# Window-routed attention, MLP and feature-gated deformable convolution over sixteen images

A Trainium2 kernel in raw Bass, and a series of changes to it. Each change is traced through the code, then its result is given.

For each of 16 images the kernel computes q, k and v in seven bands, routes each of 49 windows to its top four, and runs attention, an MLP and a feature gate. It then applies a deformable convolution over 28 tiles of two image rows each. The PE does the matmuls into PSUM, ACT and DVE evacuate and transform them, Pool builds row weights and a gather fallback for far samples (`general`), and SP issues most loads and stores. Each engine has its own program, and counted semaphores order the engines against each other, with thresholds that `cnt` scales per image. Within one engine, `drain` separates dependent instructions, and rotating buffers such as `xb`, `hats`, `wy` and `pxy` are refilled behind counts of their last readers.

## The inputs

The reference program's inputs, by name, type and shape:

~~~text
x: float32 [16, 128, 56, 56]
L0_conv_pos_w: float32 [128, 1, 3, 3]
L0_conv_pos_b: float32 [128]
L0_conv_ln1_g: float32 [128]
L0_conv_ln1_b: float32 [128]
L0_conv_qkv_w: float32 [128, 384]
L0_conv_qkv_b: float32 [384]
L0_conv_lepe_w: float32 [128, 1, 5, 5]
L0_conv_lepe_b: float32 [128]
L0_conv_wo_w: float32 [128, 128]
L0_conv_wo_b: float32 [128]
L0_conv_ln2_g: float32 [128]
L0_conv_ln2_b: float32 [128]
L0_conv_mlp_w1: float32 [128, 384]
L0_conv_mlp_b1: float32 [384]
L0_conv_mlp_w2: float32 [384, 128]
L0_conv_mlp_b2: float32 [128]
L1_conv_feat_s: float32 [2, 128, 64, 64]
L1_conv_w_atten: float32 [128, 128]
L1_conv_w_fsm: float32 [128, 128]
L1_conv_w_off: float32 [128, 256]
L1_conv_w_offmask: float32 [216, 128, 3, 3]
L1_conv_b_offmask: float32 [216]
L1_conv_w_dcn: float32 [128, 128, 3, 3]
L1_conv_b_dcn: float32 [128]
~~~

## The kernel

This version passes the check below. Parts that the changes do not touch are left out, as marked.

~~~python
from contextlib import ExitStack
import numpy as np
import concourse.bass as bass
from concourse import mybir
F32 = mybir.dt.float32
U32 = mybir.dt.uint32
ALU = mybir.AluOpType
ACT = mybir.ActivationFunctionType
AX = mybir.AxisListType
B, C, H, W = 16, 128, 56, 56
NIMG = B
PIX = H * W
HEADS, HD, NWIN, WS, TOPK = 4, 32, 7, 8, 4
P2, W2 = NWIN * NWIN, WS * WS
BAND = WS * W
NB = NWIN
HID = 3
SCALE = float(C) ** -0.5
SH, SW = 64, 64
G, KK, CG = 8, 9, 16
S = G * KK
XP = 64
NT = H // 2
TP = 2 * XP
WR = 5
SPLIT = True
CP = 4
CPG = 3
Q = CPG * 3
NS = 2 * CP
GP = CP * CPG
GS = 2 * GP
NG = 3
MID = (WR - 1) / 2.0
OFW = (H + 2) * XP + 2
PADX, PADR = W + 2, H + 2
FXR = H + 6
MROWS = PADX * G * PADR
MAGIC = 12582912.0
LOWEST = -80.0
ORDER = [(s // KK, s % KK) for s in range(S)]
NSL = NT * Q
OM, PXT, VT, WD, WYH = 0, 2, (3, 4, 6), 7, 2
PXS, BC = 5, (6, 6, 8)
# ... lines 45 to 47 left out
SWIN = 3
BSL = NWIN * SWIN
# ... lines 50 to 52 left out
NKV = 4
NOSB = 8
KV_USES = [len(range(s, P2, NKV)) for s in range(NKV)]
PIECE = (0, 0, 1, 1, 2, 2, 2)
PIECES = ((0, 2), (2, 4), (4, 7))
FXP = ((2, 16), (16, 31), (31, 45), (45, 60))
FXT = tuple(-(-max(a - 7, 0) // 2) for a, _ in FXP)
FXF = tuple((b - 1) // 2 + 1 for _, b in FXP)
CONSTS = {}
def const_layout():
    at = 0
    for name, n in (("ident", 128), ("fold", 64), ("mean", 128), ("centre", 128), ("posadd", 3 * S), ("kyrow", S),
                    ("gidx", S), ("ibase", B), ("rows", WR), ("xneg", 1), ("mid", 1), ("valid", 1), ("eps", 1),
                    ("wres", 4 * H), ("wbat", 2 * B)):
        CONSTS[name] = (at, n)
        at += n
    return at
NCONST = const_layout()
def resize_matrix(n_in, n_out):
    inv = np.float32(n_in / n_out)
    kscale = max(inv, np.float32(1.0))
    at = (np.arange(n_out, dtype=np.float32) + np.float32(0.5)) * inv - np.float32(0.5)
    x = np.abs(at[None, :] - np.arange(n_in, dtype=np.float32)[:, None]) / kscale
    w = np.maximum(np.float32(0), np.float32(1) - x)
    return (w / w.sum(0, keepdims=True)).astype(np.float32)
def constants():
    c = np.zeros((128, NCONST), np.float32)
    def put(name, v):
        a, n = CONSTS[name]
        c[:, a:a + n] = v
    p = np.arange(128)
    half, x = p // XP, p % XP
    k = np.array([k for _, k in ORDER])
    g = np.array([g for g, _ in ORDER])
    put("ident", np.eye(128))
    put("fold", np.concatenate([np.eye(64), np.eye(64)], 0))
    put("mean", 1.0 / C)
    put("centre", np.eye(128) - 1.0 / C)
    dy = np.broadcast_to((2 + half * (not SPLIT))[:, None], (128, S))
    put("posadd", np.concatenate([dy, x[:, None] + (k % 3 - 1)[None], np.zeros((128, S))], 1))
    put("kyrow", (k // 3 - 3)[None] + (half if SPLIT else 0 * half)[:, None])
    put("gidx", (PADR * G + g * PADR + 1)[None])
    put("ibase", (np.arange(B) * MROWS)[None])
    put("rows", np.arange(WR)[None])
    put("xneg", -x[:, None])
    put("mid", -MID)
    put("valid", (x < W)[:, None])
    put("eps", 1e-6)
    m = resize_matrix(SH, H)
    wres = np.zeros((4, H), np.float32)
    for y in range(H):
        for t in range(4):
# ... lines 105 to 111 left out
def build(nc, a, out):
    fmap = nc.dram_tensor("map_columns", (NIMG * MROWS, CG), F32, kind="Internal").ap()
    fm5 = fmap.rearrange("(i x g r) c -> i x g r c", x=PADX, g=G, r=PADR)
    fup = nc.dram_tensor("feat_up", (NIMG, C, PIX), F32, kind="Internal").ap()
    qd = nc.dram_tensor("q_windows", (P2, C, W2), F32, kind="Internal").ap()
    kd = nc.dram_tensor("k_windows", (P2, C, W2), F32, kind="Internal").ap()
    vd = nc.dram_tensor("v_windows", (P2, W2, C), F32, kind="Internal").ap()
    xdd = nc.dram_tensor("x_after_mlp", (NIMG, C, PIX), F32, kind="Internal").ap()
    pxd = nc.dram_tensor("sample_columns", (4, S, TP), F32, kind="Internal").ap()
    with ExitStack() as ctx:
        def sb(name, shape, dt=F32, c=ctx):
            return c.enter_context(nc.sbuf_tensor(name, shape, dt))
        def sem(name):
            return ctx.enter_context(nc.semaphore(name))
        hb = [ctx.enter_context(nc.psum_tensor(f"windows{n}", [128, 2, 512], F32)) for n in range(2)]
        bs, bv_, bm, bp = [ctx.enter_context(nc.psum_tensor(n, [128, 512], F32))
# ... lines 128 to 130 left out
        def const(name):
            at, n = CONSTS[name]
            return cst[:, at:at + n] if at < nmain else csu[:, at - nmain:at - nmain + n]
# ... lines 134 to 157 left out
        padd = sb("padd", [128, 3 * S])
        def col(n):
            return cols[:, n:n + 1]
        xpad = sb("xpad", [128, H + 4, W + 4])
# ... lines 162 to 295 left out
        block = ctx.enter_context(nc.Block())
        def hold(eng, name):
            eng.sem_inc(s_hold[name], 1)
        def image(i):
            return i if isinstance(i, int) else i[0] if i[1] == 0 else i[0] + i[1]
        def after(i, n):
            return i + n if isinstance(i, int) else (i[0], i[1] + n)
        def cnt(i, each, n):
            return i * each + n if isinstance(i, int) else i[0] * each + (i[1] * each + n)
        def wait(eng, s, n):
            if not (isinstance(n, int) and n <= 0):
                eng.wait_ge(s, n)
        def band(t, b):
            return t[:, b * BAND:(b + 1) * BAND]
        def rows_of(b):
            return lambda t: t.rearrange("p (r w c) -> p r w c", r=WS, c=WS)
        def win(t):
            return t.rearrange("p (w r c) -> p r w c", w=NWIN, c=WS)
        def tile_of(di, xi, t):
            return (di, t) if t < NT else (xi, t - NT)
        def upto(i, t):
            n = cnt(i, NT, t)
            return min(n, NIMG * NT) if isinstance(n, int) else n
        def qkv_step(n):
            m = n - Q0
            if 0 <= m < NB * QS and m % QS in STEP:
                return m // QS, STEP.index(m % QS)
            return None, None
        def post_step(n):
            m = n - P0
            if 0 <= m < NB * BSL and m % BSL <= 9:
                return m // BSL, m % BSL
            return None, None
        def offset_step(n):
            m = n - O0
            if 0 <= m < 2 * NB:
                return m // 2, m % 2
            return None, None
# ... lines 334 to 342 left out
        def conv_rows(t):
            return lambda k: (2 * t + k // 3) * XP + k % 3
        @block.sync
        def _(sp):
# ... lines 347 to 354 left out
            def map_store(i, s, n):
                sp.wait_ge(s_up, n + 1)
                sp.dma_start(fup[bass.ds(i, 1)].rearrange("a p n -> p (a n)"), fdense[s][:]).then_inc(s_fup[s], 16)
                for e in range(2):
                    sp.wait_ge(s_tev[e], n * 7 + 7)
                sp.dma_start(fm5[bass.ds(i, 1), 1:1 + W].rearrange("i x g r c -> (i x) (g r c)"),
                             fst[s][:].rearrange("p g r c -> p (g r c)")).then_inc(s_tst[s], 16)
# ... lines 362 to 375 left out
            for dst, src in loads:
                sp.dma_start(dst, src).then_inc(s_w, 16)
            def load_x(i):
                sp.dma_start(xpad[:, 2:2 + H, 2:2 + W], a["x"][bass.ds(image(i), 1)].rearrange(
                    "a p (h w) -> p (a h) w", w=W)).then_inc(s_xin, 16)
            def qkv_stores(i, b):
                w0 = b * NWIN
                sp.wait_ge(s_q, cnt(i, NB, b + 1))
                sp.dma_start(qd[w0:w0 + NWIN].rearrange("w p n -> p w n"),
                             qb[b % 2][:].rearrange("p (w n) -> p w n", w=NWIN)).then_inc(s_qst[b % 2], 16)
                sp.wait_ge(s_k, cnt(i, NB, b + 1))
                sp.dma_start(kd[w0:w0 + NWIN].rearrange("w p n -> p w n"),
                             kb[b % 2][:].rearrange("p (w n) -> p w n", w=NWIN)).then_inc(s_kst[b % 2], 16)
                sp.wait_ge(s_v, cnt(i, NB, b + 1))
                sp.dma_start(vd[w0:w0 + NWIN].rearrange("w n c -> n w c"), vb[:]).then_inc(s_vst, 16)
            def select(i):
                sp.wait_ge(s_ix, cnt(i, 1, 1))
                sp.dma_start(sel[:], ix8[0:P2, 0:TOPK]).then_inc(s_sel, 16)
                for s in range(2):
                    n = (NB + 1 - s) // 2
                    sp.wait_ge(s_qst[s], cnt(i, 16 * n, 16 * n))
                    hold(sp, "sp")
                    sp.wait_ge(s_kst[s], cnt(i, 16 * n, 16 * n))
                    hold(sp, "sp")
                sp.wait_ge(s_vst, cnt(i, 16 * NB, 16 * NB))
            def queries(i, b, part):
                j0, j1 = ((0, 4), (4, NWIN))[part]
                if b:
                    sp.wait_ge(s_sc, cnt(i, P2, (b - 1) * NWIN + j1))
                for h in range(HEADS):
                    sp.dma_start(qbd[h * HD:(h + 1) * HD, j0:j1, h, :],
                                 qd[b * NWIN + j0:b * NWIN + j1, h * HD:(h + 1) * HD].rearrange("w p n -> p w n")
                                 ).then_inc(s_qbd[part], 16)
            def keys_values(i, w):
                s = w % NKV
                if w >= NKV:
                    sp.wait_ge(s_pv, cnt(i, P2, w - NKV + 1))
                hold(sp, "sp")
                for m in range(TOPK):
                    v = sp.value_load(sel[0:1, w * TOPK + m:w * TOPK + m + 1], min_val=0, max_val=P2 - 1)
                    sp.dma_start(ksel[s][:, m * W2:(m + 1) * W2],
                                 kd[bass.ds(v, 1)].rearrange("a p n -> p (a n)")).then_inc(s_kv[s], 16)
                    sp.dma_start(vsel[s][(m % 2) * 64:(m % 2) * 64 + 64, m // 2, :],
                                 vd[bass.ds(v, 1)].rearrange("a n c -> n (a c)")).then_inc(s_kv[s], 16)
            def feat_up_band(i, b):
                sp.wait_ge(s_xm, cnt(i, NB, NB))
                if b >= 2:
                    sp.wait_ge(s_p6, cnt(i, NB, b - 1))
                hold(sp, "sp")
                sp.dma_start(ub[b % 2], fup[bass.ds(image(i), 1), :, b * BAND:(b + 1) * BAND].rearrange(
                    "a p n -> p (a n)")).then_inc(s_ub[b % 2], 16)
            def x_slot(i, n):
                if n == 0 and i == 0:
                    load_x(0)
                b, k = qkv_step(n - QS)
                if k == 0:
                    qkv_stores(i, b)
                if n == R0 + 1:
                    select(i)
                    for part in range(2):
                        queries(i, 0, part)
                    sp.wait_ge(s_sel, cnt(i, 16, 16))
                for w in range(P2):
                    if n == max(A0 + SWIN * (w - 2), R0 + 1):
                        keys_values(i, w)
                for b in range(1, NB):
                    for part, j in enumerate((3, 6)):
                        if n == A0 + SWIN * ((b - 1) * NWIN + j) + 1:
                            queries(i, b, part)
                b, k = post_step(n)
                if k == 9:
                    sp.wait_ge(s_xm, cnt(i, NB, b + 1))
                    hold(sp, "sp")
                    sp.dma_start(xdd[bass.ds(image(i), 1), :, b * BAND:(b + 1) * BAND].rearrange("a p n -> p (a n)"),
                                 band(xw, b)).then_inc(s_xst, 16)
                if n == P0 + 6 * BSL + 2:
                    sp.wait_ge(s_ol, cnt(i, NB, NB))
                    hold(sp, "sp")
                    load_x(after(i, 1))
                for b in range(NB):
                    if n == (O0 - 2 if b < 2 else O0 + 2 * (b - 2) + 2):
                        feat_up_band(i, b)
            def map_piece(i, p, done):
                wait(sp, s_win, done)
                hold(sp, "sp")
                r0, r1 = FXP[p]
                for h in range(2):
                    sp.dma_start(fx[XP * h:XP * h + W, :, r0:r1, :].rearrange("p g r c -> p g (r c)"),
                                 fm5[bass.ds(image(i), 1), 1:1 + W, :, r0 - 2:r1 - 2, :].rearrange(
                                     "a x g r c -> (a x) g (r c)")).then_inc(s_fx[p], 16)
            def load_tile(i, t):
                sp.wait_ge(s_xst, cnt(i, 16 * NB, 16 * NB))
                hold(sp, "sp")
                wait(sp, s_ost[t % 4], cnt(i, 16 * NT // 4, 16 * (t // 4)))
                hold(sp, "sp")
                sp.dma_start(xb[t % 4][:].rearrange("p h w -> p (h w)"),
                             xdd[bass.ds(image(i), 1), :, 2 * t * W:2 * (t + 1) * W].rearrange("a p n -> p (a n)")
                             ).then_inc(s_xl[t % 4], 16)
            def store_tile(i, t):
                sp.wait_ge(s_fin, cnt(i, NT, t + 1))
                hold(sp, "sp")
                sp.dma_start(out[bass.ds(image(i), 1), :, 2 * t:2 * t + 2, :].rearrange("a p h w -> p (a h w)"),
                             xb[t % 4][:].rearrange("p h w -> p (h w)")).then_inc(s_ost[t % 4], 16)
            def store_columns(i, t):
                sp.wait_ge(s_pxc, cnt(i, NT, t + 1))
                sp.dma_start(pxd[t % 4], pxs[t % 2][:]).then_inc(s_pst[t % 2], 16)
            def spread_columns(i, t, g):
                sp.wait_ge(s_pst[t % 2], cnt(i, 16 * NT // 2, 16 * (t // 2 + 1)))
                hold(sp, "sp")
                wait(sp, s_win, cnt(i, 2 * Q * NT, 2 * (Q * (t - 2) + CPG * (g + 1))))
                v = pxd[t % 4].rearrange("(k a j) n -> a k j n", a=2, j=CP)
                for h in range(2):
                    sp.dma_start(hats[XP * h:XP * h + W, t % 2, g].rearrange("p (k j) n -> p k (j n)", j=CP),
                                 v[h, CPG * g:CPG * (g + 1)].rearrange("k j n -> k (j n)").partition_broadcast(W)
                                 ).then_inc(s_hb[(t % 2) * NG + g], 16)
            def body(xi, di):
                for t in range(NT):
                    for q in range(Q):
# ... lines 494 to 523 left out
                store_tile(NIMG - 1, t)
            for s in range(4):
                sp.wait_ge(s_ost[s], 16 * NIMG * NT // 4)
            sp.wait_ge(s_xin, 16 * (NIMG + 1))
        @block.gpsimd
        def _(pool):
            def bound_masks(i, t):
                m = pxy[t % 4][:, 2 * S:3 * S]
                pool.wait_ge(s_pxy, cnt(i, NT, t + 1))
                hold(pool, "pool")
                pool.tensor_scalar(m, m, LOWEST, None, ALU.max).then_inc(s_cl, 1)
            def row_distances(i, t):
                wait(pool, s_wm, cnt(i, NT * Q, Q * (t - 1)))
                pool.wait_ge(s_pxy, cnt(i, NT, t + 1))
                pool.tensor_tensor(wy[t % 2][:], pxy[t % 4][:, 0:S].unsqueeze(2).to_broadcast([128, S, WR]),
                                   const("rows").unsqueeze(1).to_broadcast([128, S, WR]), ALU.subtract).then_inc(s_wa, 1)
            def row_weights(i, t):
                pool.wait_ge(s_msk, cnt(i, NT, t + 1))
                pool.wait_ge(s_wh, cnt(i, NT, t + 1))
                pool.tensor_tensor(wy[t % 2][:], wy[t % 2][:],
                                   pxy[t % 4][:, 2 * S:3 * S].unsqueeze(2).to_broadcast([128, S, WR]),
                                   ALU.mult).then_inc(s_wy, 1)
            def finish(i, t):
                pool.wait_ge(s_rt, cnt(i, NT, t + 1))
                pool.wait_ge(s_xl[t % 4], cnt(i, 16 * NT // 4, 16 * (t // 4 + 1)))
                x = xb[t % 4][:]
                pool.tensor_tensor(x, x, rt[t % 2][:].rearrange("p (h w) -> p h w", w=XP)[:, :, 0:W],
                                   ALU.add).then_inc(s_fin, 1)
            def general(i, t):
# ... lines 553 to 556 left out
                with pool.If(f > 0):
# ... lines 558 to 571 left out
                    pool.tensor_tensor(gtf, gfl[:], gpos[:], ALU.subtract)
                    pool.drain()
                    pool.tensor_scalar(gtf, gtf, 0.0, None, ALU.is_gt)
                    pool.drain()
                    pool.tensor_tensor(gfl[:], gfl[:], gtf, ALU.subtract)
                    pool.drain()
                    pool.tensor_scalar(gfl[:], gfl[:], float(H - 1), None, ALU.min)
                    pool.drain()
                    pool.tensor_tensor(gpos[:], gpos[:], gfl[:], ALU.subtract)
                    pool.drain()
                    pool.tensor_scalar(gfl[:, S:], gfl[:, S:], float(G * PADR), None, ALU.mult)
                    pool.drain()
                    pool.tensor_tensor(gfl[:, 0:S], gfl[:, 0:S], gfl[:, S:], ALU.add)
                    pool.drain()
                    pool.tensor_tensor(gfl[:, 0:S], gfl[:, 0:S], const("gidx"), ALU.add)
                    pool.drain()
                    for x in range(2):
                        for y in range(2):
                            pool.tensor_scalar(gix[:, :, x, y], gfl[:, 0:S], gib[:, 0:1], float(x * G * PADR + y),
                                               ALU.add, ALU.add)
                    m = p[:, 2 * S:3 * S]
                    pool.tensor_tensor(gw[:, :, 1, 1], gpos[:, 0:S], m, ALU.mult)
                    pool.drain()
                    pool.tensor_tensor(gw[:, :, 1, 0], m, gw[:, :, 1, 1], ALU.subtract)
                    pool.drain()
                    lx = gpos[:, S:].unsqueeze(2).to_broadcast([128, S, 2])
                    pool.tensor_tensor(gw[:, :, 0], gw[:, :, 1], lx, ALU.mult)
                    pool.drain()
                    pool.tensor_tensor(gw[:, :, 0], gw[:, :, 1], gw[:, :, 0], ALU.subtract)
                    pool.drain()
                    pool.tensor_tensor(gw[:, :, 1], gw[:, :, 1], lx, ALU.mult)
                    pool.drain()
                    for n in range(S // 8):
                        for s in range(8):
                            for x in range(2):
                                for y in range(2):
                                    pool.indirect_dma_start(
                                        gbuf[:, s, x, y], None, fmap,
                                        bass.IndirectOffsetOnAxis(ap=gix[:, 8 * n + s, x, y:y + 1], axis=0)
# ... lines 611 to 653 left out
        def _(pe):
# ... lines 655 to 688 left out
            def qkv_matmul(i, b, k):
                if k == 0:
# ... lines 691 to 693 left out
                    pe.wait_ge(s_pos, cnt(i, 3, PIECE[b] + 1))
                    pe.matmul(bank[:, 0:BAND], const("centre"), band(xw, b), start=True, stop=True).then_inc(s_u, 2)
                elif k == 1:
                    bank = qkv_bank(i, b, 1)
                    pe.wait_ge(s_xe, cnt(i, 3 * NB, 3 * b + 1))
                    pe.matmul(bank[:, 0:BAND], const("mean"), t2[:], start=True, stop=True).then_inc(s_u, 2)
                elif k == 2:
                    for m in range(2):
                        bank = qkv_bank(i, b, 2 + m)
                        pe.wait_ge(s_y, cnt(i, NB, b + 1))
                        pe.matmul(bank[:, 0:BAND], wqkv[:, m * C:(m + 1) * C], yw[:],
                                  start=True, stop=True).then_inc(s_u, 2)
                else:
                    bank = qkv_bank(i, b, 4)
                    pe.matmul(bank[:, 0:BAND], wqkv[:, 2 * C:], yw[:], start=True, stop=True).then_inc(s_u, 2)
                    bank = qkv_bank(i, b, 5)
                    for j in range(4):
                        mm = pe.matmul(bank[0:64, j * C:(j + 1) * C], yw[:, j * W2:(j + 1) * W2], wqkv[:, 2 * C:],
                                       start=True, stop=True)
                    mm.then_inc(s_u, 2)
            def qkv_matmul_last(i, b):
                bank = qkv_bank(i, b, 6)
                for j in range(4, NWIN):
                    mm = pe.matmul(bank[0:64, (j - 4) * C:(j - 3) * C], yw[:, j * W2:(j + 1) * W2], wqkv[:, 2 * C:],
                                   start=True, stop=True)
                mm.then_inc(s_u, 2)
            def route(i):
                pe.wait_ge(s_v, cnt(i, NB, NB))
                pe.wait_ge(s_qm, cnt(i, NB, NB))
                pe.matmul(bp[0:P2, 0:P2], qm[:], km[:], start=True, stop=True).then_inc(s_lg, 1)
            def scores(i, w):
                s, b, j = w % NKV, w // NWIN, w % NWIN
# ... lines 726 to 736 left out
            def turn(i, w):
                pe.wait_ge(s_ex, cnt(i, P2, w + 1))
                for h in range(2):
                    for m in range(2):
                        mm = pe.transpose(bs[:, (2 * h + m) * 128:(2 * h + m + 1) * 128],
                                          pr[:, h, m * 128:(m + 1) * 128], ident)
                mm.then_inc(s_tr, 1)
            def pv(i, w):
                pe.wait_ge(s_pt, cnt(i, P2, w + 1))
                for h in range(2):
                    for m in range(2):
                        mm = pe.matmul(bs[:, h * W2:(h + 1) * W2], pt[:, h, m, :],
                                       vsel[w % NKV][:, m, h * W2:(h + 1) * W2], start=(m == 0), stop=(m == 1))
                mm.then_inc(s_pv, 1)
            def post(i, b, k):
# ... lines 752 to 761 left out
                elif k == 1:
                    pe.wait_ge(s_ol, cnt(i, NB, b + 1))
                    pe.matmul(bp[:, 0:BAND], wo[:], ol[:], start=True, stop=True).then_inc(s_po, 1)
                elif k == 2:
                    pe.wait_ge(s_xa, cnt(i, NB, b + 1))
                    pe.matmul(bp[:, 0:BAND], const("centre"), band(xw, b), start=True, stop=True).then_inc(s_po, 1)
                elif k == 3:
                    pe.wait_ge(s_c2, cnt(i, NB, b + 1))
                    pe.matmul(bp[:, 0:BAND], const("mean"), t2[:], start=True, stop=True).then_inc(s_po, 1)
                elif k in (4, 5, 6):
                    m = k - 4
                    if m == 0:
                        pe.wait_ge(s_z2, cnt(i, NB, b + 1))
                    else:
                        pe.wait_ge(s_hc, cnt(i, 2 * HID * NB, 2 * (HID * b + m)))
                    pe.matmul(bp[:, 0:BAND], w1[:, m * C:(m + 1) * C], yw[:], start=True, stop=True).then_inc(s_po, 1)
                elif k == 8:
                    pe.wait_ge(s_gl, cnt(i, NB, b + 1))
# ... lines 780 to 782 left out
            def gate(i):
                pe.wait_ge(s_pl, cnt(i, 1, 1))
                pe.matmul(bp[:, 0:1], watt[:], pool1[:, 0:1], start=True, stop=True).then_inc(s_gm, 1)
            def offset_features(i, b, k):
                if k == 0:
                    pe.wait_ge(s_gw, cnt(i, 1, 1))
                    if b:
                        pe.wait_ge(s_of, cnt(i, NB, b))
                    pe.matmul(bp[:, 0:BAND], wfg[:], band(xw, b), start=True, stop=True).then_inc(s_p5, 1)
                else:
                    per = 16 * ((NB + 1 - b % 2) // 2)
                    pe.wait_ge(s_ub[b % 2], cnt(i, per, 16 * (b // 2 + 1)))
                    pe.wait_ge(s_fa, cnt(i, NB, b + 1))
                    pe.matmul(bp[:, 0:BAND], woff[:, 0, :], t1[:], start=True, stop=False)
                    pe.matmul(bp[:, 0:BAND], woff[:, 1, :], ub[b % 2], start=False, stop=True).then_inc(s_p6, 1)
            def offsets(i, t):
                pe.wait_ge(s_of, cnt(i, NB, min((2 * t + 2) // WS, NB - 1) + 1))
# ... lines 800 to 805 left out
            def turn_columns(i, t):
# ... lines 807 to 811 left out
                pe.wait_ge(s_vm, cnt(i, NT, t + 1))
                pe.matmul(bm[0:1, 472:473], vmx[:], const("valid"), start=True, stop=True).then_inc(s_fm, 1)
            def windows(i, t, q):
                if q == 0:
# ... lines 816 to 845 left out
            def deform(i, t):
                pe.wait_ge(s_ve, cnt(i, NG * NT, NG * t + NG))
                wait(pe, s_rt, cnt(i, NT, t))
                pe.wait_ge(s_fl, upto(i, t + 4))
                for k in range(KK):
                    mm = pe.matmul(bm[:, 216:344], wdcn[:, k, :], valt[:, k, :], start=(k == 0), stop=(k == KK - 1))
                mm.then_inc(s_do, 1)
            def x_first(i, n):
                m = n - A0
                if 0 <= m < SWIN * P2 and m % SWIN == 0:
                    scores(i, m // SWIN)
                if 0 <= m < SWIN * P2 and m % SWIN == 2:
                    pv(i, m // SWIN)
# ... lines 859 to 909 left out
        def _(act):
            def map_copy(n, r):
                act.wait_ge(s_tmm, n * 14 + r + 1)
                act.activation(fst[n % 2][:, :, 1 + 4 * r:5 + 4 * r, :].rearrange("p g r c -> p r g c"),
                               bs[0:W].rearrange("p (r g c) -> p r g c", r=4, g=G), ACT.Copy).then_inc(s_tev[0], 1)
# ... lines 915 to 938 left out
            def qkv(i, b, k):
                bank = [(bp, bs)[(7 * b + m) % 2] for m in range(7)]
                if k == 0:
                    if b:
                        v_last(i, b - 1)
                    act.wait_ge(s_u, cnt(i, 2 * 49, 2 * (7 * b + 1)))
                    wait(act, s_y, cnt(i, NB, b))
                    act.activation(t1[:], bank[0][:, 0:BAND], ACT.Copy)
                    act.activation(t2[:], bank[0][:, 0:BAND], ACT.Square).then_inc(s_xe, 1)
                elif k == 1:
                    act.wait_ge(s_u, cnt(i, 2 * 49, 2 * (7 * b + 2)))
                    act.activation(t2[:], bank[1][:, 0:BAND], ACT.Ln, bias=const("eps")).then_inc(s_xe, 1)
                    act.drain()
                    act.activation(t2[:], t2[:], ACT.Exp, scale=-0.5).then_inc(s_rs, 1)
                elif k == 2:
                    per = 16 * ((NB + 1 - b % 2) // 2)
                    wait(act, s_qst[b % 2], cnt(i, per, 16 * (b // 2)))
                    wait(act, s_kst[b % 2], cnt(i, per, 16 * (b // 2)))
                    wait(act, s_qm, cnt(i, NB, b - 1))
                    act.wait_ge(s_u, cnt(i, 2 * 49, 2 * (7 * b + 3)))
                    act.activation(qb[b % 2][:], bank[2][:, 0:BAND], ACT.Identity, bias=col(BQ),
                                   scale=SCALE).then_inc(s_q, 1)
                    act.wait_ge(s_u, cnt(i, 2 * 49, 2 * (7 * b + 4)))
                    act.activation(kb[b % 2][:], bank[3][:, 0:BAND], ACT.Identity, bias=col(BK)).then_inc(s_k, 1)
                else:
                    act.wait_ge(s_u, cnt(i, 2 * 49, 2 * (7 * b + 5)))
                    act.wait_ge(s_pos, cnt(i, 3, PIECE[min(b + 1, NB - 1)] + 1))
                    act.activation(
                        xpad[:, 2 + b * WS:2 + (b + 1) * WS, 2:2 + W].rearrange("p r (w c) -> p r w c", c=WS),
                        win(bank[4][:, 0:BAND]), ACT.Identity, bias=col(BV)).then_inc(s_vc, 1)
                    wait(act, s_vst, cnt(i, 16 * NB, 16 * b))
                    act.wait_ge(s_u, cnt(i, 2 * 49, 2 * (7 * b + 6)))
                    act.activation(vb[:, 0:4, :], bank[5][0:64, :].rearrange("p (w c) -> p w c", c=C),
                                   ACT.Copy).then_inc(s_xe, 1)
            def v_last(i, b):
                bank = (bp, bs)[(7 * b + 6) % 2]
                act.wait_ge(s_u, cnt(i, 2 * 49, 2 * (7 * b + 7)))
                act.activation(vb[:, 4:NWIN, :], bank[0:64, 0:3 * C].rearrange("p (w c) -> p w c", c=C),
                               ACT.Copy).then_inc(s_v, 1)
            def exps(i, w):
                act.wait_ge(s_mx, cnt(i, P2, w + 1))
                for h in range(2):
                    ex = act.activation(pr[:, h, :], bs[:, h * 256:(h + 1) * 256], ACT.Exp,
                                        bias=nmx[w % 2][:, h:h + 1], accum_out=sm[w % 2][:, h:h + 1])
                ex.then_inc(s_ex, 1)
            def copy_turned(i, w):
                act.wait_ge(s_tr, cnt(i, P2, w + 1))
                act.activation(pt[:].rearrange("p h m q -> p (h m q)"), bs[:], ACT.Copy).then_inc(s_pt, 1)
            def post(i, b, k):
                if k == 2:
                    act.wait_ge(s_po, cnt(i, 8 * NB, 8 * b + 3))
                    act.activation(t1[:], bp[:, 0:BAND], ACT.Copy)
                    act.activation(t2[:], bp[:, 0:BAND], ACT.Square).then_inc(s_c2, 1)
                elif k == 3:
                    act.wait_ge(s_po, cnt(i, 8 * NB, 8 * b + 4))
                    act.activation(t2[:], bp[:, 0:BAND], ACT.Ln, bias=const("eps"))
                    act.drain()
                    act.activation(t2[:], t2[:], ACT.Exp, scale=-0.5).then_inc(s_rs2, 1)
                elif k in (4, 5, 6):
                    m = k - 4
                    act.wait_ge(s_po, cnt(i, 8 * NB, 8 * b + 5 + m))
                    act.activation(hid[:, m, :], bp[:, 0:BAND], ACT.Identity, bias=col(M1 + m)).then_inc(s_hc, 2)
                elif k == 7:
                    act.drain()
                    act.activation(hid[:], hid[:], ACT.Gelu).then_inc(s_gl, 1)
                    act.preload_act_table_set(exp_set)
            def gate(i):
                act.wait_ge(s_gm, cnt(i, 1, 1))
                act.activation(pool1[:, 1:2], bp[:, 0:1], ACT.Relu)
                act.drain()
                act.activation(pool1[:, 2:3], pool1[:, 1:2], ACT.Exp, scale=-1.0).then_inc(s_ge, 1)
            def offset_features(i, b, k):
                if k == 0:
                    act.wait_ge(s_p5, cnt(i, NB, b + 1))
                    act.activation(t1[:], bp[:, 0:BAND], ACT.Relu).then_inc(s_fa, 1)
                else:
                    act.wait_ge(s_p6, cnt(i, NB, b + 1))
# ... lines 1016 to 1020 left out
            def column_hats(i, t, q):
                g = q // CPG
                act.wait_ge(s_hb[(t % 2) * NG + g], cnt(i, 32 * NT // 2, 32 * (t // 2 + 1)))
                v = hats[:, t % 2, g, (q % CPG) * CP:(q % CPG + 1) * CP, :].rearrange("p j n -> p (j n)")
                act.activation(v, v, ACT.Abs, bias=const("xneg"))
                act.drain()
                act.activation(v, v, ACT.Relu, scale=-1.0, bias=1.0).then_inc(s_hat, 1)
            def copy_columns(i, t):
                wait(act, s_pst[t % 2], cnt(i, 16 * NT // 2, 16 * (t // 2)))
                act.wait_ge(s_px, cnt(i, NT, t + 1))
                act.activation(pxs[t % 2][:], bv_[0:S, 384:512], ACT.Copy).then_inc(s_pxc, 1)
            def outside(i, t):
                act.wait_ge(s_pxy, cnt(i, NT, t + 1))
                wait(act, s_fm, cnt(i, NT, t))
                act.activation(tmpf[:], pxy[t % 4][:, 0:S], ACT.Abs, bias=const("mid"))
                act.drain()
                act.activation(tmpf[:], tmpf[:], ACT.Relu, bias=const("mid"), accum_out=vmx[:]).then_inc(s_vm, 1)
            def masks(i, t):
                m = pxy[t % 4][:, 2 * S:3 * S]
# ... lines 1040 to 1045 left out
            def row_hats(i, t):
                v = wy[t % 2][:].rearrange("p s r -> p (s r)")
                act.wait_ge(s_wa, cnt(i, NT, t + 1))
                act.activation(v, v, ACT.Abs)
                act.drain()
                act.activation(v, v, ACT.Relu, scale=-1.0, bias=1.0).then_inc(s_wh, 1)
            def copy_samples(i, t, g):
                wait(act, s_do, cnt(i, NT, t))
                act.wait_ge(s_vt, cnt(i, NG * NT, NG * t + g + 1))
                act.activation(valt[:, 3 * g:3 * g + 3, :].rearrange("p k q -> p (k q)"), bv_[:, 0:384],
                               ACT.Copy).then_inc(s_ve, 1)
            def relu(i, t):
                act.wait_ge(s_do, cnt(i, NT, t + 1))
                wait(act, s_fin, cnt(i, NT, t - 1))
                act.activation(rt[t % 2][:], bm[:, 216:344], ACT.Relu, bias=col(BD)).then_inc(s_rt, 1)
            def x_slot(i, n):
                m = n - A0
                if 0 <= m < SWIN * P2 and m % SWIN == 0:
                    exps(i, m // SWIN)
                b, k = qkv_step(n)
                if k is not None:
                    qkv(i, b, k)
                if n == Q0 + NB * QS:
                    v_last(i, NB - 1)
                b, k = post_step(n)
                if k is not None:
                    post(i, b, k)
                if n == G0 + 1:
                    gate(i)
                b, k = offset_step(n)
                if k is not None:
                    offset_features(i, b, k)
                if 0 <= m < SWIN * P2 and m % SWIN == 1:
                    copy_turned(i, m // SWIN)
# ... lines 1080 to 1112 left out
        def _(dve):
# ... lines 1114 to 1158 left out
            def map_copies(n):
                if n >= 2:
                    dve.wait_ge(s_tst[n % 2], 16 * (n // 2))
                for r in range(1, NT // 2, 2):
                    dve.wait_ge(s_tmm, n * 14 + r + 1)
                    dve.tensor_copy(fst[n % 2][:, :, 1 + 4 * r:5 + 4 * r, :].rearrange("p g r c -> p r g c"),
                                    bp[0:W].rearrange("p (r g c) -> p r g c", r=4, g=G)).then_inc(s_tev[1], 1)
            dve.wait_ge(s_tz, 32)
            map_image(0)
# ... lines 1168 to 1187 left out
            def pos_taps(i, n):
# ... lines 1189 to 1191 left out
                for k in (4, 0, 1, 2, 3, 5, 6, 7, 8)[3 * j:3 * j + 3]:
                    y, x = k // 3, k % 3
                    v = xpad[:, 1 + y + b0 * WS:1 + y + b1 * WS, 1 + x:1 + x + W]
                    if k == 4:
                        dve.wait_ge(s_xin, cnt(i, 16, 16))
                        wait(dve, s_p5, cnt(i, NB, 0))
                        wait(dve, s_xst, cnt(i, 16 * NB, 0))
                        last = dve.tensor_scalar(o, v, posw[:, 4:5], col(POSB), ALU.mult, ALU.add)
                    else:
                        dve.drain()
                        last = dve.scalar_tensor_tensor(out=o, in0=v, scalar=posw[:, k:k + 1], in1=o,
                                                        op0=ALU.mult, op1=ALU.add)
                if j == 2:
                    last.then_inc(s_pos, 1)
            def qkv(i, b, k):
                if k == 1:
                    if b:
                        dve.wait_ge(s_u, cnt(i, 2 * 49, 14 * b))
                    dve.wait_ge(s_rs, cnt(i, NB, b + 1))
                    dve.tensor_tensor(win(yw[:]), rows_of(b)(t1[:]), rows_of(b)(t2[:]), ALU.mult).then_inc(s_y, 1)
                elif k == 3:
                    dve.wait_ge(s_q, cnt(i, NB, b + 1))
                    dve.wait_ge(s_k, cnt(i, NB, b + 1))
                    dve.tensor_reduce(qm[:, b * NWIN:(b + 1) * NWIN], qb[b % 2][:].rearrange("p (w n) -> p w n", n=W2),
                                      AX.X, ALU.add)
                    dve.tensor_reduce(km[:, b * NWIN:(b + 1) * NWIN], kb[b % 2][:].rearrange("p (w n) -> p w n", n=W2),
                                      AX.X, ALU.add).then_inc(s_qm, 1)
            def route(i):
                dve.wait_ge(s_lg, cnt(i, 1, 1))
                dve.tensor_scalar(lg[0:P2, :], bp[0:P2, 0:P2], 1.0 / (W2 * W2), None, ALU.mult)
                dve.drain()
                dve.max(mx8[0:P2, :], lg[0:P2, :])
                dve.drain()
                dve.max_index(ix8[0:P2, :], mx8[0:P2, :], lg[0:P2, :]).then_inc(s_ix, 1)
            def maxes(i, w):
                dve.wait_ge(s_sc, cnt(i, P2, w + 1))
                dve.tensor_reduce(nmx[w % 2][:], bs[:].rearrange("p (h k) -> p h k", h=2),
                                  AX.X, ALU.max, negate=True).then_inc(s_mx, 1)
            def scale_heads(i, w):
                if w >= NOSB:
# ... lines 1232 to 1255 left out
            def post(i, b, k):
                if k == 0:
                    dve.drain()
                    dve.wait_ge(s_po, cnt(i, 8 * NB, 8 * b + 1))
                    olr = rows_of(b)(ol[:])
                    dve.tensor_tensor(olr, olr, win(bp[:, 0:BAND]), ALU.add).then_inc(s_ol, 1)
                elif k == 1:
                    dve.wait_ge(s_po, cnt(i, 8 * NB, 8 * b + 2))
# ... lines 1264 to 1272 left out
            def pooled(i):
                dve.drain()
                dve.tensor_reduce(pool1[:, 3:4], xw[:], AX.X, ALU.add)
                dve.drain()
                dve.tensor_scalar(pool1[:, 0:1], pool1[:, 3:4], 1.0 / PIX, None, ALU.mult).then_inc(s_pl, 1)
# ... lines 1278 to 1285 left out
                dve.tensor_scalar(wfg[:], wfsm[:], pool1[:, 3:4], None, ALU.mult).then_inc(s_gw, 1)
            def offsets(i, t):
                dve.wait_ge(s_om, cnt(i, NT, t + 1))
                wait(dve, s_vok, cnt(i, NT, t - 3))
                dve.tensor_tensor(pxy[t % 4][:], bm[:, 0:3 * S], padd[:], ALU.add).then_inc(s_pxy, 1)
            def flags(i, t):
                dve.wait_ge(s_fm, cnt(i, NT, t + 1))
                dve.tensor_scalar(flag[0:1, t % 4:t % 4 + 1], bm[0:1, 472:473], 0.0, None, ALU.is_gt).then_inc(s_fl, 1)
            def weigh(i, t, q):
                if q % CPG == 0:
                    dve.drain()
                if q == 0:
                    dve.wait_ge(s_wy, cnt(i, NT, t + 1))
                dve.wait_ge(s_win, cnt(i, 2 * Q * NT, 2 * (t * Q + q + 1)))
                x = hb[(t * Q + q) % 2][:, :, 0:CP * WR * CG].rearrange("p a (m c) -> p a m c", c=CG)
                w = wy[t % 2][:, q * NS:(q + 1) * NS, :].rearrange("p (a j) r -> p a (j r)", a=2)
                o = prod[:, (q % CPG) * NS:(q % CPG + 1) * NS].rearrange("p (a j) r c -> p a (j r) c", a=2)
                dve.tensor_tensor(o, x, w.unsqueeze(3).to_broadcast([128, 2, CP * WR, CG]), ALU.mult).then_inc(s_wm, 1)
            def add_rows(i, t, g):
                n = WR // 2
                dve.drain()
                dve.tensor_tensor(prod[:, :, 0:n], prod[:, :, 0:n], prod[:, :, n:2 * n], ALU.add)
# ... lines 1308 to 1311 left out
                dve.tensor_tensor(val[t % 2][:, g * GS * CG:(g + 1) * GS * CG].rearrange("p (s c) -> p s c", c=CG),
                                  prod[:, :, 0], prod[:, :, 2 if n == 3 else 4], ALU.add).then_inc(s_val, 1)
            def x_slot(i, n):
                if n < 9:
                    pos_taps(i, n)
                b, k = qkv_step(n)
                if k is not None:
                    qkv(i, b, k)
                if n == R0:
                    route(i)
                b, k = post_step(n)
                if k is not None:
                    post(i, b, k)
                if n == G0:
                    pooled(i)
                if n == G0 + 2:
                    gate(i)
                b, taps = lepe_taps(n)
                for k in taps:
                    lepe(i, b, k)
# ... lines 1332 to 1356 left out
def kernel(**inputs):
# ... lines 1358 to 1384 left out
    aps = {k: nc.dram_tensor("in_" + k, x.shape, mybir.dt.from_np(x.dtype), kind="ExternalInput").ap()
           for k, x in arrays.items()}
    out = nc.dram_tensor("out", (B, C, H, W), F32, kind="ExternalOutput").ap()
# ... lines 1388 to 1391 left out
~~~

## The check

Each version is built for the chip and then run in the instruction-level simulator with its race detector on. The run must end, and the outputs must be finite and agree with the reference within bounds. A version can fail by a data race (a PSUM bank conflict among them), a semaphore race, a deadlock, NaN or inf, wrong values, a read of memory that it has not written, or a refusal by the build. The simulator fills memory that was never written with NaN and refuses most reads of bytes that still belong to an earlier tile.

## Change 1, to the kernel above

~~~diff
--- before.py
+++ after.py
@@ -22,8 +22,8 @@
 XP = 64
 NT = H // 2
 TP = 2 * XP
-WR = 5
-SPLIT = True
+WR = 6
+SPLIT = False
 CP = 4
 CPG = 3
 Q = CPG * 3
@@ -88,7 +88,7 @@
     put("fold", np.concatenate([np.eye(64), np.eye(64)], 0))
     put("mean", 1.0 / C)
     put("centre", np.eye(128) - 1.0 / C)
-    dy = np.broadcast_to((2 + half * (not SPLIT))[:, None], (128, S))
+    dy = np.broadcast_to((2 + (0 if SPLIT else half))[:, None], (128, S))
     put("posadd", np.concatenate([dy, x[:, None] + (k % 3 - 1)[None], np.zeros((128, S))], 1))
     put("kyrow", (k // 3 - 3)[None] + (half if SPLIT else 0 * half)[:, None])
     put("gidx", (PADR * G + g * PADR + 1)[None])
@@ -394,9 +394,7 @@
                 for s in range(2):
                     n = (NB + 1 - s) // 2
                     sp.wait_ge(s_qst[s], cnt(i, 16 * n, 16 * n))
-                    hold(sp, "sp")
                     sp.wait_ge(s_kst[s], cnt(i, 16 * n, 16 * n))
-                    hold(sp, "sp")
                 sp.wait_ge(s_vst, cnt(i, 16 * NB, 16 * NB))
             def queries(i, b, part):
                 j0, j1 = ((0, 4), (4, NWIN))[part]
@@ -421,12 +419,13 @@
                 sp.wait_ge(s_xm, cnt(i, NB, NB))
                 if b >= 2:
                     sp.wait_ge(s_p6, cnt(i, NB, b - 1))
-                hold(sp, "sp")
                 sp.dma_start(ub[b % 2], fup[bass.ds(image(i), 1), :, b * BAND:(b + 1) * BAND].rearrange(
                     "a p n -> p (a n)")).then_inc(s_ub[b % 2], 16)
             def x_slot(i, n):
-                if n == 0 and i == 0:
-                    load_x(0)
+                if n == 0:
+                    wait(sp, s_ol, cnt(i, NB, 0))
+                    if isinstance(i, int) and i == 0:
+                        load_x(0)
                 b, k = qkv_step(n - QS)
                 if k == 0:
                     qkv_stores(i, b)
@@ -445,19 +444,16 @@
                 b, k = post_step(n)
                 if k == 9:
                     sp.wait_ge(s_xm, cnt(i, NB, b + 1))
-                    hold(sp, "sp")
                     sp.dma_start(xdd[bass.ds(image(i), 1), :, b * BAND:(b + 1) * BAND].rearrange("a p n -> p (a n)"),
                                  band(xw, b)).then_inc(s_xst, 16)
                 if n == P0 + 6 * BSL + 2:
                     sp.wait_ge(s_ol, cnt(i, NB, NB))
-                    hold(sp, "sp")
                     load_x(after(i, 1))
                 for b in range(NB):
                     if n == (O0 - 2 if b < 2 else O0 + 2 * (b - 2) + 2):
                         feat_up_band(i, b)
             def map_piece(i, p, done):
                 wait(sp, s_win, done)
-                hold(sp, "sp")
                 r0, r1 = FXP[p]
                 for h in range(2):
                     sp.dma_start(fx[XP * h:XP * h + W, :, r0:r1, :].rearrange("p g r c -> p g (r c)"),
@@ -465,15 +461,12 @@
                                      "a x g r c -> (a x) g (r c)")).then_inc(s_fx[p], 16)
             def load_tile(i, t):
                 sp.wait_ge(s_xst, cnt(i, 16 * NB, 16 * NB))
-                hold(sp, "sp")
                 wait(sp, s_ost[t % 4], cnt(i, 16 * NT // 4, 16 * (t // 4)))
-                hold(sp, "sp")
                 sp.dma_start(xb[t % 4][:].rearrange("p h w -> p (h w)"),
                              xdd[bass.ds(image(i), 1), :, 2 * t * W:2 * (t + 1) * W].rearrange("a p n -> p (a n)")
                              ).then_inc(s_xl[t % 4], 16)
             def store_tile(i, t):
                 sp.wait_ge(s_fin, cnt(i, NT, t + 1))
-                hold(sp, "sp")
                 sp.dma_start(out[bass.ds(image(i), 1), :, 2 * t:2 * t + 2, :].rearrange("a p h w -> p (a h w)"),
                              xb[t % 4][:].rearrange("p h w -> p (h w)")).then_inc(s_ost[t % 4], 16)
             def store_columns(i, t):
@@ -481,7 +474,6 @@
                 sp.dma_start(pxd[t % 4], pxs[t % 2][:]).then_inc(s_pst[t % 2], 16)
             def spread_columns(i, t, g):
                 sp.wait_ge(s_pst[t % 2], cnt(i, 16 * NT // 2, 16 * (t // 2 + 1)))
-                hold(sp, "sp")
                 wait(sp, s_win, cnt(i, 2 * Q * NT, 2 * (Q * (t - 2) + CPG * (g + 1))))
                 v = pxd[t % 4].rearrange("(k a j) n -> a k j n", a=2, j=CP)
                 for h in range(2):
@@ -530,7 +522,6 @@
             def bound_masks(i, t):
                 m = pxy[t % 4][:, 2 * S:3 * S]
                 pool.wait_ge(s_pxy, cnt(i, NT, t + 1))
-                hold(pool, "pool")
                 pool.tensor_scalar(m, m, LOWEST, None, ALU.max).then_inc(s_cl, 1)
             def row_distances(i, t):
                 wait(pool, s_wm, cnt(i, NT * Q, Q * (t - 1)))
@@ -578,7 +569,6 @@
                     pool.tensor_scalar(gfl[:], gfl[:], float(H - 1), None, ALU.min)
                     pool.drain()
                     pool.tensor_tensor(gpos[:], gpos[:], gfl[:], ALU.subtract)
-                    pool.drain()
                     pool.tensor_scalar(gfl[:, S:], gfl[:, S:], float(G * PADR), None, ALU.mult)
                     pool.drain()
                     pool.tensor_tensor(gfl[:, 0:S], gfl[:, 0:S], gfl[:, S:], ALU.add)
@@ -598,7 +588,6 @@
                     pool.tensor_tensor(gw[:, :, 0], gw[:, :, 1], lx, ALU.mult)
                     pool.drain()
                     pool.tensor_tensor(gw[:, :, 0], gw[:, :, 1], gw[:, :, 0], ALU.subtract)
-                    pool.drain()
                     pool.tensor_tensor(gw[:, :, 1], gw[:, :, 1], lx, ALU.mult)
                     pool.drain()
                     for n in range(S // 8):
@@ -1292,10 +1281,10 @@
                 dve.wait_ge(s_fm, cnt(i, NT, t + 1))
                 dve.tensor_scalar(flag[0:1, t % 4:t % 4 + 1], bm[0:1, 472:473], 0.0, None, ALU.is_gt).then_inc(s_fl, 1)
             def weigh(i, t, q):
+                if q == 0:
+                    dve.wait_ge(s_wy, cnt(i, NT, t + 1))
                 if q % CPG == 0:
                     dve.drain()
-                if q == 0:
-                    dve.wait_ge(s_wy, cnt(i, NT, t + 1))
                 dve.wait_ge(s_win, cnt(i, 2 * Q * NT, 2 * (t * Q + q + 1)))
                 x = hb[(t * Q + q) % 2][:, :, 0:CP * WR * CG].rearrange("p a (m c) -> p a m c", c=CG)
                 w = wy[t % 2][:, q * NS:(q + 1) * NS, :].rearrange("p (a j) r -> p a (j r)", a=2)
~~~

The change sets WR to 6 and SPLIT to False, removes the shown holds after waits except the one in keys_values, removes two Pool drains in general, swaps the s_wy wait and drain in weigh, and adds an s_ol wait in x_slot. Two things are to be checked: whether six rows cover every sample through windows, wy and add_rows, and whether general's in-place writes to gfl and gw follow the earlier reads.

`CP * WR * CG` is now 4 × 6 × 16 = 384 of the 512 columns in each plane of `hb`, `const("rows")` holds 0 to 5, and `wy` has six weights per sample. The row centres are 2 and 3, `MID` is 2.5, and `outside` flags rows beyond 0 to 5. In `add_rows`, `n` is 3: rows 3 to 5 fold onto 0 to 2 and the last line picks row 2. The rows agree.

In `general`, `pool.tensor_tensor(gpos[:], gpos[:], gfl[:], ALU.subtract)` reads 144 columns of `gfl`. The scaling of `gfl[:, S:]` now follows it directly and writes columns 72 to 143. For the race detector issue order alone does not put that write behind the read. This pair precedes the `gw` pair, and the race detector stops on it.

A chip would not be harmed: by the Trainium skill, "GPSIMD Engine Reference", each core finishes its share of an instruction before starting the next.

Verdict: it fails with a data race.

Result: the version failed with a data race.

~~~text
RaceCondition: Single-core race (core 0)
WRITE(gfl) without proper synchronization with prior op READ(gfl) which is Pool instruction #1616, but this WRITE is only synchronized with Pool instructions through #1615.
Prior Instruction I-46543 :  PL TensorTensor out=[dt.float32@gpos_set:[[144, 128], [1, 144]]] in=[dt.float32@gpos_set:[[144, 128], [1, 144]], dt.float32@gfl_set:[[144, 128], [1, 144]]] op=AluOpType.subtract 
Current Instruction I-46544 :  PL TensorScalarPtr out=[dt.float32@gfl_set+72:[[144, 128], [1, 72]]] in=[dt.float32@gfl_set+72:[[144, 128], [1, 72]], 464] op0=AluOpType.mult reverse0=False op1=AluOpType.bypass reverse1=False apply_transpose=False is_tensor_scalar_addr=False is_scalar_tensor_tensor=False is_tensor_tensor_scan=False negate_second_output=False 
~~~

## Change 2, to the kernel above

~~~diff
--- before.py
+++ after.py
@@ -481,7 +481,6 @@
                 sp.dma_start(pxd[t % 4], pxs[t % 2][:]).then_inc(s_pst[t % 2], 16)
             def spread_columns(i, t, g):
                 sp.wait_ge(s_pst[t % 2], cnt(i, 16 * NT // 2, 16 * (t // 2 + 1)))
-                hold(sp, "sp")
                 wait(sp, s_win, cnt(i, 2 * Q * NT, 2 * (Q * (t - 2) + CPG * (g + 1))))
                 v = pxd[t % 4].rearrange("(k a j) n -> a k j n", a=2, j=CP)
                 for h in range(2):
@@ -598,7 +597,6 @@
                     pool.tensor_tensor(gw[:, :, 0], gw[:, :, 1], lx, ALU.mult)
                     pool.drain()
                     pool.tensor_tensor(gw[:, :, 0], gw[:, :, 1], gw[:, :, 0], ALU.subtract)
-                    pool.drain()
                     pool.tensor_tensor(gw[:, :, 1], gw[:, :, 1], lx, ALU.mult)
                     pool.drain()
                     for n in range(S // 8):
~~~

The change removes the hold between the s_pst and s_win waits in spread_columns, and the Pool drain in general between the subtraction into gw[:, :, 0] and the in-place multiply of gw[:, :, 1]. Two things are to be checked: whether the hats DMA still starts only after both waits are met, and whether the subtraction has read gw[:, :, 1] before the multiply overwrites it.

`hold` is `eng.sem_inc(s_hold[name], 1)`, which blocks on nothing. In `spread_columns` the SP queue still meets the `s_pst[t % 2]` wait for 16 × (t // 2 + 1) within the image, then the `s_win` wait for 2 × (9(t - 2) + 3(g + 1)), and only then each `dma_start` into `hats`. The first covers the column store that the load reads back, the second the window steps of tile t - 2 that used the same slot and group. Both still gate the load.

In `general` the subtraction reads `gw[:, :, 1]` and the multiply overwrites it. Both walk the same 72 × 2 = 144 elements in the same order, so element n is read at step n of the earlier instruction and written at step n of the later one. On a chip, by the Trainium skill, "GPSIMD Engine Reference", one core serves the same 16 partitions in both and starts the second after its share of the first, so no write overtakes a read there. The multiply does not touch `gw[:, :, 0]`, and the drain behind it still precedes the gathers.

Verdict: it passes the check.

Result: the version passed the check.

## Change 3, on top of change 2

~~~diff
--- before.py
+++ after.py
@@ -481,6 +481,7 @@
                 sp.dma_start(pxd[t % 4], pxs[t % 2][:]).then_inc(s_pst[t % 2], 16)
             def spread_columns(i, t, g):
                 sp.wait_ge(s_pst[t % 2], cnt(i, 16 * NT // 2, 16 * (t // 2 + 1)))
+                hold(sp, "sp")
                 wait(sp, s_win, cnt(i, 2 * Q * NT, 2 * (Q * (t - 2) + CPG * (g + 1))))
                 v = pxd[t % 4].rearrange("(k a j) n -> a k j n", a=2, j=CP)
                 for h in range(2):
@@ -529,7 +530,6 @@
             def bound_masks(i, t):
                 m = pxy[t % 4][:, 2 * S:3 * S]
                 pool.wait_ge(s_pxy, cnt(i, NT, t + 1))
-                hold(pool, "pool")
                 pool.tensor_scalar(m, m, LOWEST, None, ALU.max).then_inc(s_cl, 1)
             def row_distances(i, t):
                 wait(pool, s_wm, cnt(i, NT * Q, Q * (t - 1)))
@@ -577,7 +577,6 @@
                     pool.tensor_scalar(gfl[:], gfl[:], float(H - 1), None, ALU.min)
                     pool.drain()
                     pool.tensor_tensor(gpos[:], gpos[:], gfl[:], ALU.subtract)
-                    pool.drain()
                     pool.tensor_scalar(gfl[:, S:], gfl[:, S:], float(G * PADR), None, ALU.mult)
                     pool.drain()
                     pool.tensor_tensor(gfl[:, 0:S], gfl[:, 0:S], gfl[:, S:], ALU.add)
@@ -597,6 +596,7 @@
                     pool.tensor_tensor(gw[:, :, 0], gw[:, :, 1], lx, ALU.mult)
                     pool.drain()
                     pool.tensor_tensor(gw[:, :, 0], gw[:, :, 1], gw[:, :, 0], ALU.subtract)
+                    pool.drain()
                     pool.tensor_tensor(gw[:, :, 1], gw[:, :, 1], lx, ALU.mult)
                     pool.drain()
                     for n in range(S // 8):
~~~

The change restores the hold in spread_columns and the drain between the gw operations, and removes the hold in bound_masks and the drain in general after the subtraction into gpos. Two things are to be checked: whether the s_pxy wait alone orders bound_masks after the write of pxy, and whether the subtraction has read gfl before gfl[:, S:] is scaled in place.

`offsets` on the DVE writes all of `pxy[t % 4]` and carries `.then_inc(s_pxy, 1)`, so the count reaches 28i + t + 1 when that write has completed. `bound_masks` waits for exactly `cnt(i, NT, t + 1)` before its in-place maximum over columns 144 to 215. The removed `hold` only added 1 to `s_hold` and blocked nothing, so the wait alone orders this place.

In `general`, `pool.tensor_tensor(gpos[:], gpos[:], gfl[:], ALU.subtract)` reads `gfl` columns 0 to 143. Directly behind it the scaling by `float(G * PADR)` reads and writes `gfl[:, S:]`, columns 72 to 143. The two walks are offset by 72: the scaling's first write lands on a column that the subtraction reads at its step 72. With neither a drain nor a semaphore between the two instructions, the race detector finds no order between that write and the earlier read, and reports it.

The chip would not be harmed, because each Q7 core completes its own 16 partitions of the subtraction before it begins the scaling on them; the simulator's rule is what breaks.

Verdict: it fails with a data race.

Result: the version failed with a data race.

~~~text
RaceCondition: Single-core race (core 0)
WRITE(gfl) without proper synchronization with prior op READ(gfl) which is Pool instruction #1616, but this WRITE is only synchronized with Pool instructions through #1615.
Prior Instruction I-47148 :  PL TensorTensor out=[dt.float32@gpos_set:[[144, 128], [1, 144]]] in=[dt.float32@gpos_set:[[144, 128], [1, 144]], dt.float32@gfl_set:[[144, 128], [1, 144]]] op=AluOpType.subtract 
Current Instruction I-47149 :  PL TensorScalarPtr out=[dt.float32@gfl_set+72:[[144, 128], [1, 72]]] in=[dt.float32@gfl_set+72:[[144, 128], [1, 72]], 464] op0=AluOpType.mult reverse0=False op1=AluOpType.bypass reverse1=False apply_transpose=False is_tensor_scalar_addr=False is_scalar_tensor_tensor=False is_tensor_tensor_scan=False negate_second_output=False 
~~~
